# A change to a kernel

A Trainium2 kernel in raw Bass. Each change is traced through the code before it is run; then its result is given, and at the end why.

## The inputs

The reference program's inputs, by name, type and shape:

~~~text
x: float32 [8, 100, 256]
ctx_512: float32 [8, 361, 128]
L0_attn_Wk: float32 [256, 256]
L0_attn_bk: float32 [256]
L0_attn_Wv: float32 [256, 1024]
L0_attn_bv: float32 [1024]
L0_attn_Wf: float32 [1024, 256]
L0_attn_bf: float32 [256]
L0_xattn_Wq: float32 [256, 256]
L0_xattn_bq: float32 [256]
L0_xattn_Wk: float32 [128, 256]
L0_xattn_bk: float32 [256]
L0_xattn_Wv: float32 [128, 256]
L0_xattn_bv: float32 [256]
L0_ffn_W_shared: float32 [256, 256]
L0_ffn_b_shared: float32 [256]
L0_ffn_W_experts: float32 [8, 256, 256]
L0_ffn_b_experts: float32 [8, 256]
L0_ffn_W_router: float32 [8, 256]
L0_ffn_b_router: float32 [8]
L1_attn_w_qkv: float32 [768, 256]
L1_attn_w_proj: float32 [256, 256]
L1_attn_b_proj: float32 [256]
L1_xattn_Wq: float32 [256, 256]
L1_xattn_bq: float32 [256]
L1_xattn_Wk: float32 [128, 256]
L1_xattn_bk: float32 [256]
L1_xattn_Wv: float32 [128, 256]
L1_xattn_bv: float32 [256]
L1_xattn_Wo: float32 [256, 256]
L1_xattn_bo: float32 [256]
L1_ffn_centroids: float32 [8, 256]
L1_ffn_routing_bias: float32 [8]
L1_ffn_Wfc_r: float32 [8, 1024, 256]
L1_ffn_Wproj_r: float32 [8, 256, 1024]
L1_ffn_Wfc_sh: float32 [2, 1024, 256]
L1_ffn_Wproj_sh: float32 [2, 256, 1024]
L2_attn_w_qkv: float32 [256, 768]
L2_attn_b_qkv: float32 [768]
L2_attn_w_proj: float32 [256, 256]
L2_attn_b_proj: float32 [256]
L2_xattn_Wq: float32 [256, 1024]
L2_xattn_Wk: float32 [128, 1024]
L2_xattn_Wv: float32 [128, 1024]
L2_xattn_Wo: float32 [1024, 256]
L2_xattn_bo: float32 [256]
L2_ffn_w1_w: float32 [1024, 256]
L2_ffn_w1_s: float32 [1024]
L2_ffn_w2_w: float32 [1024, 256]
L2_ffn_w2_s: float32 [1024]
L2_ffn_h1_w: float32 [1024, 1024]
L2_ffn_h1_s: float32 [1024]
L2_ffn_h2_w: float32 [1024, 1024]
L2_ffn_h2_s: float32 [1024]
L2_ffn_w3_w: float32 [256, 1024]
L2_ffn_w3_s: float32 [256]
L3_attn_Wq: float32 [256, 256]
L3_attn_Wk: float32 [256, 64]
L3_attn_Wv: float32 [256, 64]
L3_attn_Wo: float32 [256, 256]
L3_xattn_Wq: float32 [256, 256]
L3_xattn_Wkv: float32 [512, 128]
L3_xattn_Wo: float32 [256, 256]
L3_ffn_gru_w_ih: float32 [3072, 256]
L3_ffn_gru_w_hh: float32 [3072, 1024]
L3_ffn_expr_w: float32 [1024, 256]
L3_ffn_ctx_w: float32 [1024, 256]
L3_ffn_ctx_b: float32 [1024]
L3_ffn_gate_w: float32 [8, 512, 256]
L3_ffn_up_w: float32 [8, 512, 256]
L3_ffn_down_w: float32 [8, 256, 512]
L3_ffn_shared_gate_w: float32 [512, 256]
L3_ffn_shared_up_w: float32 [512, 256]
L3_ffn_shared_down_w: float32 [256, 512]
~~~

## The kernel

This version passes the check below. Parts that the changes do not touch are left out, as marked.

~~~python
from contextlib import ExitStack, contextmanager
import numpy as np
import concourse.bass as bass
from concourse import mybir
F32 = mybir.dt.float32
I32 = mybir.dt.int32
ACT = mybir.ActivationFunctionType
ALU = mybir.AluOpType
AX = mybir.AxisListType.X
B, S, D, E = 8, 100, 256, 8
T = B * S
P = 128
C = D // P
NK, KR, KC = 361, 121, 3
# ... lines 15 to 23 left out
LAP = 10
LAPS = S // LAP
ROWS = LAP * B
TILES = -(-T // P)
CAP = -(-T // P) * P
# ... lines 29 to 36 left out
CONST, CONST_N = packing(("ident", P), ("rank", E), ("causal", S), ("window", S), ("cos", S), ("sin", S), ("m1", 4), ("m4", 4), ("ones", P),
# ... lines 38 to 74 left out
PAIR_TILES = (T * 2 + E * (P - 1)) // P
TWO_HALVES = [(0, 0), (1, 0), (0, 1), (1, 1)] + [(f, half) for f in range(2, 8) for half in range(2)]
class Count:
    def __init__(self, eng, sems):
        self.eng, self.sems = eng, sems
        self.before, self.now = dict(d_evac=2, a_evac=2), {}
        self.lap, self.per, self.parity = None, {}, {"d": 0, "a": 0}
    def add(self, key, n=1):
# ... lines 83 to 86 left out
    def value(self, key, n):
        value = self.before.get(key, 0) + n
        assert value > 0, (key, value)
        if self.lap is not None and self.per.get(key, 0):
            return self.lap * self.per[key] + value
# ... lines 92 to 97 left out
    def laps(self, laps, per):
# ... lines 99 to 101 left out
        with self.eng.Fori(0, laps) as lap:
            self.lap = lap
            yield lap
# ... lines 105 to 108 left out
        self.now, self.lap, self.per = {}, None, {}
def build(nc, dram, out):
    with ExitStack() as ctx:
# ... lines 112 to 119 left out
        arena = sb("arena", [P, ARENA])
        stats = sb("stats", [S, B, 8])
        rstd = sb("rstd", [S, 2 * B])
        idle = sb("idle", [S, 96])
# ... lines 124 to 138 left out
        region_rows = scratch("region_rows", (E * CAP, D + 1))
# ... lines 140 to 148 left out
        def cst(name):
            at, n = CONST[name]
            return const[:, at:at + n]
        ident, ones, ones8 = cst("ident"), cst("ones"), cst("ones8")[0:1, :]
# ... lines 153 to 229 left out
        gram = arena[0:ROWS, AT_WIH + 4096:AT_WIH + 4736].rearrange("p (c q) -> p c q", c=LAPS)
        gsq = arena[0:ROWS, 21400:22040].rearrange("p (c q) -> p c q", c=LAPS)
        dots = arena[0:ROWS, AT_WIH + 5376:AT_WIH + 5616].rearrange("p (q c e) -> p q c e", q=3, c=LAPS)
        pen = arena[0:S, AT_WIH + 5616:AT_WIH + 5632]
        tabs = arena[0:ROWS, 14300:14380].rearrange("p (c e) -> p c e", c=LAPS)
# ... lines 235 to 247 left out
        base_l = lap_block(ROWS, E)
# ... lines 249 to 251 left out
        tops_l = lap_block(ROWS, 2 * LAPS).rearrange("p (c k) -> p c k", c=LAPS)
        r_inv = lap_block(ROWS, LAPS * E).rearrange("p (c e) -> p c e", c=LAPS)
# ... lines 254 to 257 left out
        count_l = lap_block(1, 5 * E).rearrange("p (k e) -> p k e", k=5)
# ... lines 259 to 345 left out
        names = (
            "d_full", "d_evac", "a_full", "a_evac",
            "xn", "root_in", "root_out", "gate_d", "gate_e", "turn0", "turn1", "v_step", "a_step", "silu", "phase", "raw",
            "gates0", "gates1", "pre", "rz_done", "n_in", "n_done", "h_new", "h_turned", "xw0", "xw1", "l_x0", "l_x1", "l_whh",
# ... lines 350 to 353 left out
            "l_zero", "l_sorted", "l_held", "l_up0", "l_up1", "l_up2", "l_down0", "l_down1", "l_down2", "l_shared",
            "l_px0", "l_px1", "l_px2", "l_py0", "l_py1", "l_back0", "l_back1", "l_back2", "l_back3",
            "l_const", "l_scales", "l_x", "l_xb", "l_wv", "l_wf", "l_wa", "l_wb", "l_wc", "l_rb", "l_w2", "l_s0", "l_s1",
            "l_s2", "l_s3", "l_w3", "l_gru", "l_cw", "l_h0", "l_h1", "l_gu", "l_dn", "l_ew", "l_seen", "l_expr", "l_pad",
            "o_turn", "l_out")
        sem = {name: ctx.enter_context(nc.semaphore(name)) for name in names}
# ... lines 360 to 369 left out
        def before(table, ph, i, own=0):
# ... lines 371 to 406 left out
        def _(pe):
# ... lines 408 to 413 left out
            def evacuated(ring, unit=None):
                n.wait(ring + "_evac", n.got(ring + "_evac") if unit is None else unit)
# ... lines 416 to 865 left out
            nc.tensor.transpose(u[0:S, 0:S], cst("causal")[0:S, :], ident[0:S, 0:S]).then_inc(sem[full_], 1)
            stream("A")
            def turn_rest(ph):
# ... lines 869 to 871 left out
                evacuated("a")
# ... lines 873 to 905 left out
            def turn_pairs(stage, t):
                if stage == 0:
                    pe.wait_ge(sem["l_px%d" % (t % 3)], rows_of(0, t, 3))
                else:
                    pe.wait_ge(sem["l_pz%d" % (t % 5)], 16 * (t // 5 + 1))
                if t >= 2:
                    pe.wait_ge(sem["xt_evac"], stage * PAIR_TILES + t - 1)
                for kk in range(C):
                    rows = pair_x[:, t % 3, kk * P:kk * P + P] if stage == 0 else sorted_x[:, t % 5, kk * P:kk * P + P]
                    last = nc.tensor.transpose(banks[:, t % 2, kk * P:kk * P + P], rows, ident)
                last.then_inc(sem["xt_full"], 1)
# ... lines 917 to 931 left out
            def pairs_down(t, k):
                evacuated("a", k)
# ... lines 934 to 949 left out
            evacuated("a")
# ... lines 951 to 953 left out
            turn_pairs(0, 0)
            ups = []
            RING["a"] = 2
            for t in range(PAIR_TILES + 1):
                if t + 1 < PAIR_TILES:
                    turn_pairs(0, t + 1)
                if t < PAIR_TILES:
                    ups.append(pairs_up(t))
                if t >= 1:
                    pairs_down(t - 1, ups[t - 1])
# ... lines 964 to 966 left out
            evacuated("a")
# ... lines 968 to 977 left out
            evacuated("d")
            MARK["slots"] = []
            for i in range(16):
                source = h0T if i < 8 else h1T
                if i == 8:
                    evacuated("a")
# ... lines 984 to 987 left out
            evacuated("a")
# ... lines 989 to 1023 left out
            evacuated("a")
            evacuated("d")
            def gates(i, c, blocks, opens=False):
                for ub in blocks:
                    for j in range(4):
                        last = nc.tensor.matmul(banks[32 * j:32 * j + 32, 2 * c + i, 0:384].rearrange("p (g n) -> p g n", g=3),
                                                hT[:, 1 - i, 32 * ub:32 * ub + 32], whh[:, ub, j, :, c * P:(c + 1) * P],
                                                start=opens and ub == blocks[0], stop=ub == 7, skip_group_check=True)
                return last
            def rank_lap(lap, bank):
                pe.wait_ge(sem["picked"], lap + 1)
                chosen_l = work_l[:, 11, 0, :]
                nc.tensor.matmul(banks[0:ROWS, bank, 0:E], earlier_l, chosen_l, start=True, stop=True, skip_group_check=True)
                nc.tensor.matmul(banks[0:ROWS, bank, E:2 * E], ones[0:ROWS, 0:ROWS], chosen_l, start=True, stop=True, skip_group_check=True
                                 ).then_inc(sem["ranked"], 1)
            def step_of(i, turned):
                pe.wait_ge(sem["h_turned"], turned + 1)
                gates(i, 0, (0, 1, 2, 3), opens=True)
                gates(i, 1, (0, 1), opens=True)
                pe.wait_ge(sem["h_turned"], turned + 2)
                gates(i, 0, (4, 5, 6, 7)).then_inc(sem["gates0"], 1)
                gates(i, 1, (2, 3))
                gates(i, 1, (4, 5, 6, 7)).then_inc(sem["gates1"], 1)
            pe.wait_ge(sem["l_whh"], 16 * 32)
# ... lines 1048 to 1058 stand in the diff
            def gated_up(t):
                pairs_ready(1, t)
                for u_, ring in enumerate("ad"):
                    u, k = open_unit(ring)
                    for f in range(4):
                        for kk in range(C):
                            last = nc.tensor.matmul(u[:, f * P:f * P + P], gate_up_w[t % 3][:, u_, kk, f * P:f * P + P], pair_xT[:, t % 2, kk, :],
                                                    start=kk == 0, stop=kk == C - 1, skip_group_check=True)
                    full(ring, last)
                MARK["up1"].append(n.value("d_full", k))
                return k
            def gated_down(t, k):
                evacuated("d", k)
                pe.wait_ge(sem["l_down%d" % (t % 3)], load_of(1, t))
                u, k = open_unit("d")
                for f in range(4):
                    last = nc.tensor.matmul(u[:, 0:D], pair_h[:, t % 2, f, :], small_down_w[t % 3][:, f, :], start=f == 0, stop=f == 3)
                full("d", last)
                MARK["down1"].append(n.value("d_full", k))
            def gated_features(i):
                for u_, ring in enumerate("ad"):
                    f = i // 2
                    all_features(ring, [(gate_up_w[shared_slot][:, u_, kk, f * P:(f + 1) * P], XNT[:, kk, :]) for kk in range(C)], i % 2)
            pe.wait_ge(sem["l_up%d" % shared_slot], load_of(1, shared_slot))
            for i in range(5):
                gated_features(i)
            rank_lap(LAPS, 2)
# ... lines 1086 to 1096 stand in the diff
                if t < PAIR_TILES:
# ... lines 1098 to 1106 stand in the diff
        @block.scalar
        def _(act):
            n = Count(act, sem)
            def take():
                n.next("a_full")
                bank = RING["a"] + n.parity["a"]
                n.parity["a"] ^= 1
                n.add("a_evac")
                return banks[:, bank, :]
            def evac(dst, rows, cols, func=ACT.Copy, scale=1.0):
                nc.scalar.activation(dst, like(dst, take()[0:rows, 0:cols]), func, scale=scale).then_inc(sem["a_evac"], 1)
            def taken(*key):
                u, full_, evac_, value = unit_of(key)
                act.wait_ge(sem[full_], value)
                return u, evac_
            def evacuate(dst, rows, cols, *key, func=ACT.Copy, bias=0.0, scale=1.0):
                u, evac_ = taken(*key)
                nc.scalar.activation(dst, u[0:rows, 0:cols], func, bias=bias, scale=scale).then_inc(sem[evac_], 1)
            def group_work(ph, i, r):
                qA = mem[ph].get("qA")
# ... lines 1127 to 1346 left out
            with act.Fori(0, S // 2) as t:
# ... lines 1348 to 1357 left out
            def gated_features(i):
                u = take()
                if i >= 2:
                    n.wait("d_evac", gated + i - 1)
                nc.scalar.activation(silu3[:, i % 2, :], u[:, 0:HALF], ACT.Silu).then_inc(sem["a_evac"], 1)
            for i in range(8):
                gated_features(i)
# ... lines 1365 to 1374 left out
        def _(dve):
            n = Count(dve, sem)
            steps = [0]
            def step(ins):
                steps[0] += 1
                ins.then_inc(sem["v_step"], 1)
                dve.wait_ge(sem["v_step"], steps[0])
            def settle():
                step(nc.vector.memset(idle[:, 0:1], 0.0))
            signals = [1]
            def signal(key, by=1):
                signals[0] += 1
                nc.vector.memset(idle[:, signals[0]:signals[0] + 1], 0.0).then_inc(sem[key], by)
            @contextmanager
            def laps(count, per):
                dve.sem_clear(sem["v_step"])
                steps[0] = 0
                with n.laps(count, per) as lap:
                    yield lap
# ... lines 1394 to 1403 left out
                last.then_inc(sem["d_evac"], 1)
# ... lines 1405 to 1410 left out
            def inverse_root(y, x, t):
                step(nc.vector.tensor_scalar(x, x, EPS, None, ALU.add))
                step(nc.vector.tensor_scalar(y.bitcast(I32), x.bitcast(I32), 1, None, ALU.arith_shift_right))
                step(nc.vector.tensor_scalar(y.bitcast(I32), y.bitcast(I32), -1.0, float(0x5F3759DF), ALU.mult, ALU.add))
# ... lines 1415 to 1422 left out
            def pick_two(nb, value, score):
# ... lines 1424 to 1426 left out
                rank = cst("rank")[0:S, :].unsqueeze(1).to_broadcast([S, nb, E])
                hot = (8, 9)
                for r in range(2):
                    step(nc.vector.tensor_reduce(col(2), score, AX, ALU.max))
                    step(nc.vector.tensor_tensor(t(3), score, wide_(col(2)), ALU.is_equal))
                    step(nc.vector.tensor_tensor(t(4), t(3), rank, ALU.mult))
# ... lines 1433 to 1438 left out
            def shares(nb):
                t = lambda i: small[:, i, 0:nb, :]
                col = lambda i: small[:, i, 0:nb, 0:1]
                nc.vector.tensor_tensor(col(11), col(10), col(7), ALU.subtract).then_inc(sem["gate_d"], 1)
# ... lines 1443 to 1464 left out
            def statistics(b):
                step(nc.vector.bn_stats(stats[:, b, 0:6], X[:, b * D:(b + 1) * D]))
                step(nc.vector.bn_aggr(stats[:, b, 6:8], stats[:, b, 0:6]))
                if b % 4 == 3:
# ... lines 1469 to 1471 left out
                    nc.vector.tensor_scalar(y.bitcast(I32), y.bitcast(I32), -1.0, float(0x5F3759DF), ALU.mult, ALU.add
                                            ).then_inc(sem["known"], 1)
            rotations = [0]
            def rotated(dst, key, scale, shift):
                rotations[0] += 1
                turn_c, turn_s = turn[:, rotations[0] % 2, 0:4 * S], turn[:, rotations[0] % 2, 4 * S:]
                for part, (name, t) in enumerate((("cos", turn_c), ("sin", turn_s))):
                    u, _ = taken(*key, part)
                    table = cst(name).unsqueeze(1).to_broadcast([P, 4, S])
# ... lines 1481 to 1499 left out
            def tops_of(ph, i, c):
                kind, tops = kind_of(ph, i), mem[ph]["tops"]
                dve.wait_ge(sem["sc_full"], before(ROUNDS, ph, i, c + 1))
                if kind in ("first", "band", "causal"):
                    rows = banks[0:S, 0:4, 0:4 * S].rearrange("p j (c k) -> p j c k", c=4)
                    over = cst("window" if kind == "band" else "causal")[0:S, :].unsqueeze(1).unsqueeze(1).to_broadcast([S, 4, 4, S])
# ... lines 1506 to 1524 left out
            def mask_rows(ph, i, t):
                dve.wait_ge(sem["t_full"], before(TILES_OF, ph, i, t + 1))
                rows = banks[0:S, 4:6, 0:4 * S].rearrange("p j (c q) -> p j c q", c=4)
                table = cst("window")[0:S, :] if kind_of(ph, i) == "band" else causalT[:, :]
                over = table.unsqueeze(1).unsqueeze(1).to_broadcast([S, 2, 4, S])
                nc.vector.tensor_tensor(rows, rows, over, ALU.add).then_inc(sem["t_masked"], 1)
            def one_over(ph, u, row):
                m = mem[ph]
                step(nc.vector.transpose(m["sT"], u[:, 0:416]))
                step(nc.vector.reciprocal(m["rec"], m["sT"].rearrange("p (k e) -> p k e", e=32)[:, :, row]))
# ... lines 1535 to 1597 left out
            def wide_step(ph, i, r, e):
# ... lines 1599 to 1605 left out
                if 0 <= p + 1 < 8 * B:
# ... lines 1607 to 1609 left out
                    for jj in range(2):
                        row = Pw[:, (p + 1) % 4, jj, 0:NK]
                        last = nc.vector.tensor_scalar(row, row, peaks2[:, 2, (p + 1) % 4, jj:jj + 1], None, ALU.mult)
# ... lines 1613 to 1678 left out
            nc.vector.memset(stats[:, :, :], 0.0).then_inc(sem["d_evac"], 2)
# ... lines 1680 to 1682 left out
            dve.wait_ge(sem["l_x"], 16)
# ... lines 1684 to 1690 left out
            for b in range(4):
                last = nc.vector.tensor_scalar(XN[:, b * D:(b + 1) * D], X[:, b * D:(b + 1) * D], stats[:, b, 6:7],
                                               rstd[:, b:b + 1], ALU.subtract, ALU.mult)
# ... lines 1694 to 1702 left out
            def norm_rest(ph):
                ready = norms_before(ph, len(KINDS[ph]), 0) + 1
                inverse_root(rstd[:, 4:B], stats[:, 4:B, 7], rstd[:, B + 4:])
                for b in range(4, B):
                    last = nc.vector.tensor_scalar(XN[:, b * D:(b + 1) * D], X[:, b * D:(b + 1) * D], stats[:, b, 6:7],
                                                   rstd[:, b:b + 1], ALU.subtract, ALU.mult)
# ... lines 1709 to 1715 left out
            def sort_tables():
                rank = cst("rank")[0:S, :]
                nc.vector.tensor_scalar(earlier, cst("causal")[0:S, :], -1.0, None, ALU.is_lt)
                nc.vector.tensor_tensor(below, rank.unsqueeze(1).to_broadcast([S, E, E]), rank.unsqueeze(2).to_broadcast([S, E, E]), ALU.is_gt)
                nc.vector.tensor_scalar(steps_of, rank, float(P), -float(P), ALU.mult, ALU.add)
                for k in range(3):
                    last = nc.vector.tensor_scalar(tile_no[:, k * E:k * E + E], rank[0:1], -1.0, float(E * (k + 1)), ALU.mult, ALU.add)
# ... lines 1723 to 1725 left out
            def pairs_placed():
                u = take()
                count, tiles, first, end, base = (count8[:, k] for k in range(5))
                step(nc.vector.tensor_copy(count, u[0:S, B * E:B * E + E]))
                step(nc.vector.tensor_tensor(work8, count.unsqueeze(2).to_broadcast([S, E, E]), steps_of.unsqueeze(1).to_broadcast([S, E, E]),
# ... lines 1731 to 1734 left out
                step(nc.vector.tensor_scalar(base, first, float(P), None, ALU.mult))
# ... lines 1736 to 1746 left out
                step(nc.vector.tensor_scalar(tiles_f, tiles_f, float(E - 1), None, ALU.min))
                nc.vector.tensor_copy(tiles_i, tiles_f).then_inc(sem["tiles_known"], 1)
            def shared_rows(then=None, batches=range(B)):
                for b in batches:
                    xs = X[:, b * D:(b + 1) * D]
                    emptied(nc.vector.tensor_tensor(xs, xs, take()[0:S, 0:D], ALU.add))
                    if then is not None:
                        own()
                        then(b)
                own()
# ... lines 1757 to 1801 left out
            shared_rows()
            pair_tiles(0)
            pairs_back(0)
            shared_rows(statistics)
# ... lines 1806 to 1837 left out
            for i in range(2 * TILES):
# ... lines 1839 to 1843 left out
                if i == 0:
# ... lines 1845 to 1847 left out
                    signal("h_new", 2)
# ... lines 1849 to 1855 left out
            def step_of(i, at_):
                for c in range(2):
                    k = 2 * i + c + 1
                    us = slice(c * P, (c + 1) * P)
                    hn = banks[:, 2 * c + i, 2 * P:3 * P]
                    dve.wait_ge(sem["gates%d" % c], at_(2, i + 1))
                    if c == 0:
                        dve.wait_ge(sem["l_x%d" % i], at_(64, 64))
                    nc.vector.tensor_tensor(pre[:, c, :].rearrange("p (g n) -> p g n", g=2),
                                            banks[:, 2 * c + i, 0:2 * P].rearrange("p (g n) -> p g n", g=2),
                                            xin[:, i, 0:2, us], ALU.add).then_inc(sem["pre"], 1)
                    dve.wait_ge(sem["rz_done"], at_(4, k))
                    step(nc.vector.tensor_tensor(t1[:, us], rz[:, c, 0:P], hn, ALU.mult))
                    nc.vector.tensor_tensor(t1[:, us], t1[:, us], xin[:, i, 2, us], ALU.add).then_inc(sem["n_in"], 1)
                    step(nc.vector.tensor_tensor(zh[:, us], rz[:, c, P:2 * P], h[:, 1 - i, us], ALU.mult))
                    dve.wait_ge(sem["n_done"], at_(4, k))
                    step(nc.vector.tensor_tensor(cand[:, us], cand[:, us], omz[:, us], ALU.mult))
                    if c == 0:
                        dve.wait_ge(sem["l_h%d" % i], at_(64, 64))
                    nc.vector.tensor_tensor(h[:, i, us], cand[:, us], zh[:, us], ALU.add).then_inc(sem["h_new"], 1)
                    dve.wait_ge(sem["h_new"], at_(4, k + 2))
                    nc.vector.transpose(hT[:, i, us], h[:, i, us]).then_inc(sem["h_turned"], 1)
# ... lines 1878 to 1891 left out
                    dst = dots[:, (1, 2, 0)[k], chunk, :]
                    m = E
                    last = nc.vector.tensor_reduce(dst, into[:, 0:m * ED].rearrange("p (o e d) -> p o e d", o=1, d=ED), AX, ALU.add)
                else:
                    pair_products(k - 2, at_)
                    pair_sums(k - 2, chunk, at_)
            def pair_products(s_, at_):
                m = E - s_
                step(nc.vector.tensor_tensor(prod[:, at_, 0:m * ED], seen[:, 0:m * ED], seen[:, s_ * ED:], ALU.mult))
            def pair_sums(s_, chunk, at_):
                m = E - s_
                nc.vector.tensor_reduce(gram[:, chunk, s_:s_ + (m - 1) * (E + 1) + 1:E + 1],
                                        prod[:, at_, 0:m * ED].rearrange("p (o e d) -> p o e d", o=1, d=ED), AX, ALU.add)
            def lap_tables():
                rank = cst("rank")[0:ROWS, :]
                causal = cst("causal")[0:ROWS, :]
                step(nc.vector.tensor_scalar(earlier_l, causal[:, 0:ROWS], -1.0, None, ALU.is_lt))
                step(nc.vector.tensor_scalar(prod[:, 1, 0:S], causal, -1.0, None, ALU.is_gt))
                step(nc.vector.tensor_reduce(ids_f[:, 0:1], prod[:, 1, 0:S], AX, ALU.add))
                step(nc.vector.tensor_scalar(ids_f[:, 1:2], ids_f[:, 0:1], float(T - ROWS), None, ALU.add))
# ... lines 1912 to 1917 stand in the diff
                    last = nc.vector.tensor_scalar(tile_no_l[:, k * E:k * E + E], one, -1.0, float(E * (k + 1)), ALU.mult, ALU.add)
                step(last)
            def norms_of(chunk):
                x = dots[:, 0:2, chunk, :]
                y, t, z = roots_l[:, 0], roots_l[:, 1], roots_l[:, 2]
                step(nc.vector.tensor_scalar(z, x, 1e-30, None, ALU.max))
                step(nc.vector.tensor_scalar(y.bitcast(I32), z.bitcast(I32), 1, None, ALU.arith_shift_right))
                step(nc.vector.tensor_scalar(y.bitcast(I32), y.bitcast(I32), -1.0, float(0x5F3759DF), ALU.mult, ALU.add))
                for _ in range(3):
                    step(nc.vector.tensor_tensor(t, y, y, ALU.mult))
                    step(nc.vector.tensor_tensor(t, t, z, ALU.mult))
                    step(nc.vector.tensor_scalar(t, t, -0.5, 1.5, ALU.mult, ALU.add))
                    step(nc.vector.tensor_tensor(y, y, t, ALU.mult))
                step(nc.vector.tensor_tensor(t, x, y, ALU.mult))
            def scores_of(chunk):
                w = lambda i: work_l[:, i]
                inv = r_inv[:, chunk, :]
                step(nc.vector.tensor_scalar(w(2), roots_l[:, 1, 0], 1e-12, None, ALU.max))
                step(nc.vector.reciprocal(w(3), w(2)))
                step(nc.vector.tensor_copy(inv, w(3)))
# ... lines 1938 to 1946 left out
            def top_of(chunk, r):
                w = lambda i: work_l[:, i]
                rank = cst("rank")[0:ROWS, :].unsqueeze(1)
# ... lines 1950 to 1952 left out
                step(nc.vector.tensor_tensor(w(4), w(3), rank, ALU.mult))
# ... lines 1954 to 1961 left out
            def lap_placed(lap, bank):
                dve.wait_ge(sem["ranked"], lap)
                step(nc.vector.tensor_tensor(place_l, banks[0:ROWS, bank, 0:E], base_l, ALU.add))
                step(nc.vector.tensor_tensor(base_l, base_l, banks[0:ROWS, bank, E:2 * E], ALU.add))
                for k in range(2):
                    step(nc.vector.tensor_tensor(work_l[:, 10, 0], place_l, work_l[:, 8 + k, 0], ALU.mult))
                    step(nc.vector.tensor_reduce(rows_fl[:, k:k + 1], work_l[:, 10, 0], AX, ALU.add))
                step(nc.vector.tensor_scalar(ids_f, ids_f, float(ROWS), None, ALU.add))
                dve.wait_ge(sem["l_sorted"], 32 * lap + (16 * 16 - 32))
                step(nc.vector.tensor_copy(row_ids, ids_f))
                nc.vector.tensor_copy(rows_il, rows_fl).then_inc(sem["placed"], 1)
            signal("seen_used")
            with dve.Fori(0, LAP // 2) as t:
                for i in range(2):
                    step_of(i, lambda a, b_: a * t + b_)
# ... lines 1977 to 1981 left out
            with dve.Fori(1, LAPS) as lap:
                chunk = bass.ds(lap - 1, 1)
                for k in range(LAP):
                    step_of(k % 2, lambda a, b_: (a * LAP // 2) * lap + (a * (k // 2) + b_))
                    if k == 0:
                        dve.wait_ge(sem["l_seen"], 16 * lap)
                        dots_of(1, chunk, 0)
                    if k == 1:
                        dots_of(2, chunk, 1)
                    if k == 2:
                        settle()
                        norms_of(chunk)
                    if k == 3:
                        scores_of(chunk)
                        dots_of(8, chunk, 0)
                    if k == 4:
                        top_of(chunk, 0)
                        dots_of(7, chunk, 1)
                    if k == 5:
                        top_of(chunk, 1)
                        lap_chosen()
                        dots_of(6, chunk, 0)
                    if k == 6:
# ... lines 2005 to 2018 stand in the diff
                settled()
            last_lap = slice(LAPS - 1, LAPS)
            dve.wait_ge(sem["l_seen"], 16 * (LAPS - 1 + 5))
            dots_of(1, last_lap, 0)
            dots_of(2, last_lap, 1)
            def gated_features(i):
                n.next("a_evac")
                emptied(nc.vector.tensor_tensor(h3[:, i // 2, i % 2 * HALF:i % 2 * HALF + HALF], take()[:, 0:HALF], silu3[:, i % 2, :], ALU.mult))
            gated_features(0)
            settle()
            norms_of(last_lap)
            gated_features(1)
            scores_of(last_lap)
            gated_features(2)
            top_of(last_lap, 0)
            gated_features(3)
            top_of(last_lap, 1)
            lap_chosen()
# ... lines 2037 to 2046 stand in the diff
            step(nc.vector.tensor_reduce(first, square_l, AX, ALU.add))
            step(nc.vector.tensor_tensor(end, first, tiles, ALU.add))
            step(nc.vector.tensor_tensor(tiles_cl, end.unsqueeze(1).to_broadcast([1, 24, E]), tile_no_l.unsqueeze(2).to_broadcast([1, 24, E]), ALU.is_le))
            step(nc.vector.tensor_tensor(tiles_pl, tiles_cl, tiles.unsqueeze(1).to_broadcast([1, 24, E]), ALU.mult))
            passed, expert, region = tiles_fl[:, 0], tiles_fl[:, 1], tiles_fl[:, 2]
            step(nc.vector.tensor_reduce(expert, tiles_cl, AX, ALU.add))
            step(nc.vector.tensor_reduce(passed, tiles_pl, AX, ALU.add))
            step(nc.vector.tensor_scalar(expert, expert, float(E - 1), None, ALU.min))
            step(nc.vector.scalar_tensor_tensor(region, expert, float(CAP // P), tile_no_l, ALU.mult, ALU.add))
            step(nc.vector.tensor_tensor(region, region, passed, ALU.subtract))
# ... lines 2057 to 2064 stand in the diff
            t7 = tabs.rearrange("p c e -> p (c e)")
            def penalty(t):
                if t < 5:
                    dots_of(t + 3, last_lap, t % 2)
                if t == 4:
                    dots_of(8, last_lap, 1)
                    dots_of(9, last_lap, 0)
                if t == 5:
                    settle()
                    for s_ in range(1, E):
                        m = E - s_
                        last = nc.vector.tensor_copy(gram[:, :, E * s_:E * s_ + (m - 1) * (E + 1) + 1:E + 1],
                                                     gram[:, :, s_:s_ + (m - 1) * (E + 1) + 1:E + 1])
                    step(nc.vector.tensor_copy(gram[:, :, 0:E * E:E + 1], dots[:, 0]))
                    step(nc.vector.tensor_tensor(g4, g4, r_inv.unsqueeze(3).to_broadcast([ROWS, LAPS, E, E]), ALU.mult))
                if t == 6:
                    step(nc.vector.tensor_tensor(g4, g4, r_inv.unsqueeze(2).to_broadcast([ROWS, LAPS, E, E]), ALU.mult))
                    step(nc.vector.tensor_scalar(gram[:, :, 0:E * E:E + 1], gram[:, :, 0:E * E:E + 1], -1.0, None, ALU.add))
                    step(nc.vector.tensor_tensor(gsq, gram, gram, ALU.mult))
                    nc.vector.tensor_reduce(t7, sums_of(gsq), AX, ALU.add).then_inc(sem["root_in"], 1)
                if t == 9:
                    dve.wait_ge(sem["root_out"], 1)
                    step(nc.vector.tensor_scalar(tabs, tabs, 1e-12, None, ALU.max))
                    step(nc.vector.reciprocal(tabs, tabs))
                    step(nc.vector.tensor_tensor(gr, gr, t7.unsqueeze(2).to_broadcast([ROWS, LAPS * E, E]), ALU.mult))
                if t == 10:
                    step(nc.vector.tensor_tensor(gsq, gram, gram, ALU.mult))
                    nc.vector.tensor_reduce(pen[0:ROWS, 8:9], gsq.rearrange("p c q -> p (c q)"), AX, ALU.add).then_inc(sem["pen_in"], 1)
                if t == 13:
                    dve.wait_ge(sem["pen_full"], 1)
                    dve.wait_ge(sem["l_tops"], 32)
                    step(nc.vector.tensor_scalar(pen[:, 9:10], banks[0:S, 3, 0:1], 1.0 / T, 1.0, ALU.mult, ALU.add))
                    step(nc.vector.tensor_scalar(tops_back, tops_back, pen[:, 9:10], None, ALU.mult))
                    nc.vector.tensor_tensor(small[:, 11, :, 0], tops_back[:, :, 1], tops_back[:, :, 0], ALU.subtract).then_inc(sem["gate_d"], 1)
                    n.add("gate_d")
                if t == 17:
                    col = lambda i: small[:, i, :, 0:1]
                    n.next("gate_e")
# ... lines 2103 to 2110 stand in the diff
        @block.gpsimd
        def _(pool):
            steps = [0]
            def step(ins):
                steps[0] += 1
                ins.then_inc(sem["g_step"], 1)
                pool.wait_ge(sem["g_step"], steps[0])
            def norm_group(ph, s, g):
                pool.wait_ge(sem["known"], norms_before(ph, s, g) + 1)
                four = slice(4 * g, 4 * g + 4)
                x, y, t = stats[:, four, 7], rstd[:, four], rstd[:, B + 4 * g:B + 4 * g + 4]
                for _ in range(3):
                    step(nc.gpsimd.tensor_tensor(t, y, y, ALU.mult))
                    step(nc.gpsimd.tensor_tensor(t, t, x, ALU.mult))
                    step(nc.gpsimd.tensor_scalar(t, t, -0.5, 1.5, ALU.mult, ALU.add))
                    step(nc.gpsimd.tensor_tensor(y, y, t, ALU.mult))
                for b in range(4 * g, 4 * g + 4):
                    last = nc.gpsimd.tensor_scalar(XN[:, b * D:(b + 1) * D], X[:, b * D:(b + 1) * D], stats[:, b, 6:7],
                                                   rstd[:, b:b + 1], ALU.subtract, ALU.mult)
                last.then_inc(sem["ln"], 1)
# ... lines 2131 to 2202 left out
            for lap in range(1, LAPS + 1):
                pool.wait_ge(sem["placed"], lap + 1)
                pool.wait_ge(sem["l_src"], 32 * lap)
# ... lines 2206 to 2215 left out
        def _(sp):
# ... lines 2217 to 2220 left out
            sp.dma_start(*x_halves[0]).then_inc(sem["l_x"], 16)
# ... lines 2222 to 2286 left out
                    sp.wait_ge(sem["d_full"], MARK["shared3_up"])
# ... lines 2288 to 2292 left out
            def load_down(stage, t):
                if t == 1 and stage == 0:
                    sp.wait_ge(sem["d_full"], MARK["shared1_down"])
                if t >= 3:
                    sp.wait_ge(sem["d_full"], MARK["down%d" % stage][t - 3])
                experts, n_ = ((pjs, 2048), (dns, 1024))[stage]
                sp.dma_start(words(down_at[stage][t % 3], n_), experts[bass.ds(expert_of(stage, t), 1)].rearrange("o p n -> (o p) n")
                             if t < PAIR_TILES else experts[E + 1]).then_inc(sem["l_down%d" % (t % 3)], 16)
# ... lines 2301 to 2307 left out
            def tile_transfers(stage, last):
                sp.wait_ge(sem["tiles_known"], stage + 1)
                for t in range(2):
                    load_up(stage, t)
                    load_down(stage, t)
                sp.wait_ge(sem["l_sorted"], 16 * 16 * (stage + 1))
                for t in range(3):
                    load_rows(stage, t)
                for t in range(PAIR_TILES + 2):
                    if t + 2 <= last:
                        load_up(stage, t + 2)
                    if t + 3 < PAIR_TILES:
                        load_rows(stage, t + 3)
                    if t + 2 <= last:
                        load_down(stage, t + 2)
                    if t >= 2:
                        store_rows(stage, t - 2)
            region_tiles = region_rows.rearrange("(t p) w -> t p w", p=P)
            def load_sorted(t):
                if t >= 5:
                    sp.wait_ge(sem["xt_full"], PAIR_TILES + t - 4)
                    sp.wait_ge(sem["l_pv%d" % ((t - 5) % 2)], rows_of(0, t - 5, 2))
                at_ = sp.value_load(region_il[0:1, t:t + 1], min_val=0, max_val=E * CAP // P - 1)
                sp.dma_start(sorted_x[:, t % 5], region_tiles[bass.ds(at_, 1)].rearrange("o p w -> (o p) w")).then_inc(sem["l_pz%d" % (t % 5)], 16)
# ... lines 2332 to 2344 stand in the diff
                        load_sorted(t + 3)
                    load_down(1, t + 2)
                    if t == 3:
                        sp.dma_start(top_rows.rearrange("(c p) k -> p c k", p=ROWS), tops_l).then_inc(sem["l_tops"], 16)
                    if t == 5:
                        sp.wait_ge(sem["l_tops"], 16)
                        sp.dma_start(tops_back, top_rows.rearrange("(s b) k -> s b k", b=B)).then_inc(sem["l_tops"], 16)
                for i in range(2):
                    sp.wait_ge(sem["l_pv%d" % i], rows_of(0, PAIR_TILES - 2 + i, 2))
                for g in range(4):
                    for k in range(2):
                        rows = pair_vals[1 + k * T:1 + (k + 1) * T].rearrange("(s b) d -> s b d", b=B)
                        sp.dma_start(pair_back[:, 2 * g:2 * g + 2, k], rows[:, 2 * g:2 * g + 2]).then_inc(sem["l_fin%d" % g], 16)
            gus = dram["gu"].rearrange("(e p) n -> e p n", e=E3)
            dns = dram["dn"].rearrange("(e p) n -> e p n", e=E3)
            tile_transfers(0, PAIR_TILES)
            sp.wait_ge(sem["phase"], 2)
            load(arena[:, AT_W12:AT_W12 + 2048], "w1", "l_w2")
            load(arena[:, AT_W12 + 2048:AT_W12 + 4096], "w2", "l_w2")
            blank_at = WA["r_a_bv"][0]
# ... lines 2365 to 2406 left out
            def load_x(row, i):
                for j in range(4):
                    src_ = x_rows[bass.ds(row, 1), j].rearrange("o b g u -> (o b) g u")
                    sp.dma_start(xin[32 * j:32 * j + B, i], src_).then_inc(sem["l_x%d" % i], 16)
            def store_h(row, i):
                for j in range(4):
                    sp.dma_start(by_group[bass.ds(row, 1), j].rearrange("o b u -> (o b) u"), h[32 * j:32 * j + B, i, :]
                                 ).then_inc(sem["l_h%d" % i], 16)
            seen_rows = history.rearrange("(c s) b g -> c (s b) g", s=LAP)
            expr_rows = shown.rearrange("(c p) g -> c p g", p=ROWS)
            load_whh(parts[0:8])
            for i in range(2 * TILES):
                rows = min(P, T - i % TILES * P)
                later = i - TILES + 1
                sp.wait_ge(sem["a_evac"], MARK["xw"]["a_evac"] + (3 * i + 3 if later <= 0 else 3 * TILES + later))
                sp.wait_ge(sem["d_evac"], MARK["xw"]["d_evac"] + (3 * i + 3 if later <= 0 else 3 * TILES + later) + (i > 0))
                if later <= 0:
                    sp.dma_start(xw[i * P:i * P + rows, :], xw_out[0:rows, i % 2, :]).then_inc(sem["xw%d" % (i % 2)], 16)
                    load_whh(parts[8 + 4 * i:12 + 4 * i])
                else:
                    at_ = (i - TILES) * P
                    sp.dma_start(shown[at_:at_ + rows, :], xw_out[0:rows, i % 2, 0:G]).then_inc(sem["xw%d" % (i % 2)], 16)
                if i == 0:
                    load(pre_on, "ew", "l_ew")
                if i == 3:
                    for k in range(2):
                        load_x(k, k)
            sp.dma_start(xw[T:T + 2 * B, :], xw_out[0:2 * B, 0, :]).then_inc(sem["l_pad"], 16)
            sp.wait_ge(sem["l_pad"], 16)
# ... lines 2436 to 2444 stand in the diff
            def load_sources(chunk, lap):
                sp.wait_ge(sem["l_sorted"], 32 * lap + (16 * 16 - 32))
                for k in range(2):
                    sp.dma_start(row_src[:, k, 0:D], xn_chunks[chunk].rearrange("o p d -> (o p) d")).then_inc(sem["l_src"], 16)
            sp.wait_ge(sem["l_xnr"], 16)
# ... lines 2450 to 2480 stand in the diff
                sp.wait_ge(sem["phase"], 5 + g)
                sp.dma_start(out[4 * g:4 * g + 4].rearrange("b s d -> s b d"), X[:, 4 * g * D:4 * g * D + 4 * D].rearrange("s (b d) -> s b d", b=4)
                             ).then_inc(sem["l_out"], 16)
            sp.wait_ge(sem["l_out"], 32)
def rows_first(w):
    k, m = w.shape
    return np.ascontiguousarray(w.reshape(k // P, P, m).transpose(1, 0, 2).reshape(P, -1))
def pad_heads(w):
    w = w.reshape(-1, H, HD)
    out = np.zeros((w.shape[0], H, 32), w.dtype)
    out[:, :, :HD] = w
    return out.reshape(w.shape[0], H * 32)
def columns(bias):
    return np.ascontiguousarray(bias.reshape(-1, P).T)
def pack(where, total, parts):
    out = np.zeros((P, total), np.float32)
    for name, (at, m) in where.items():
        a = parts[name]
        a = a.reshape(1, -1) if a.ndim == 1 else a
# ... lines 2500 to 2502 left out
def constants():
# ... lines 2504 to 2513 left out
    return dict(
        ident=np.eye(P, dtype=np.float32), rank=np.tile(E - np.arange(E, dtype=np.float32), (P, 1)),
# ... lines 2516 to 2584 left out
~~~

## The check

Each version is built for the chip and then run in the instruction-level simulator with its race detector on. The run must end, and the outputs must be finite and agree with the reference within bounds. A version can fail by a data race, a semaphore race, a deadlock, NaN or inf, wrong values, a read of memory that it has not written, or a refusal by the build. The simulator fills memory that was never written with NaN and refuses most reads of bytes that still belong to an earlier tile.

## Change 1, to the kernel above

~~~diff
--- before.py
+++ after.py
@@ -1048,11 +1048,13 @@
             with pe.Fori(0, LAP // 2) as t:
                 for i in range(2):
                     step_of(i, 4 * t + 2 * i)
-            with pe.Fori(1, LAPS) as lap:
-                for k in range(LAP):
-                    step_of(k % 2, 2 * LAP * lap + 2 * k)
-                    if k == 6:
-                        rank_lap(lap, 4)
+            for lap in range(1, LAPS):
+                with pe.Fori(0, LAP // 2 - 1) as t:
+                    for i in range(2):
+                        step_of(i, 4 * t + (2 * LAP * lap + 2 * i))
+                rank_lap(lap, 4)
+                for i in range(2):
+                    step_of(i, 2 * LAP * lap + 2 * (LAP - 2) + 2 * i)
             def penalty_sum():
                 pe.wait_ge(sem["pen_in"], 1)
                 nc.tensor.matmul(banks[0:S, 3, 0:1], ones[0:ROWS, 0:S], pen[0:ROWS, 8:9], start=True, stop=True).then_inc(sem["pen_full"], 1)
@@ -1086,11 +1088,13 @@
             for i in range(5, 8):
                 gated_features(i)
             MARK["shared3_up"] = n.value("d_full", n.got("d_full"))
-            turn_pairs(1, 0)
-            ups = []
             def held_rows(batches):
                 for b in batches:
                     tokens("d", [(h3[:, f, b:T:B], held_down[:, f, :]) for f in range(4)], D)
+            pe.wait_ge(sem["l_held"], 16)
+            held_rows(range(4))
+            turn_pairs(1, 0)
+            ups = []
             for t in range(PAIR_TILES + 1):
                 if t + 1 < PAIR_TILES:
                     turn_pairs(1, t + 1)
@@ -1098,9 +1102,6 @@
                     ups.append(gated_up(t))
                 if t == 11:
                     penalty_sum()
-                if t == PAIR_TILES:
-                    pe.wait_ge(sem["l_held"], 16)
-                    held_rows(range(4))
                 if t >= 1:
                     gated_down(t - 1, ups[t - 1])
             held_rows(range(4, B))
@@ -1912,6 +1913,7 @@
                 step(nc.vector.tensor_scalar(ids_f[:, 0:1], ids_f[:, 0:1], float(-ROWS), None, ALU.add))
                 step(nc.vector.tensor_scalar(base_l, rank, -float(CAP), float(E * CAP), ALU.mult, ALU.add))
                 one = rank[0:1]
+                nc.vector.tensor_scalar(count_l[:, 4], one, -float(CAP), float(E * CAP), ALU.mult, ALU.add)
                 nc.vector.tensor_tensor(below_l, one.unsqueeze(1).to_broadcast([1, E, E]), one.unsqueeze(2).to_broadcast([1, E, E]), ALU.is_gt)
                 nc.vector.tensor_scalar(steps_l, one, -float(P), float(E * P), ALU.mult, ALU.add)
                 for k in range(3):
@@ -2005,14 +2007,13 @@
                         dots_of(3, chunk, 1)
                         dots_of(9, chunk, 0)
                     if k == 7:
-                        lap_placed(lap, 4)
                         pair_products(3, 1)
-                    if k == 8:
                         pair_sums(3, chunk, 1)
                         pair_products(2, 0)
-                        step(nc.vector.memset(idle[:, 0:1], 0.0))
                         nc.vector.memset(idle[:, 0:1], 0.0).then_inc(sem["seen_used"], 1)
+                    if k == 8:
                         pair_sums(2, chunk, 0)
+                        lap_placed(lap, 4)
                     if k == 9:
                         dve.wait_ge(sem["l_expr"], 16 * lap + 16)
                         dots_of(0, bass.ds(lap, 1), 1)
@@ -2037,10 +2038,8 @@
             signal("scored")
             gated_features(4)
             lap_placed(LAPS, 2)
-            gated_features(5)
             count, tiles, first, end = (count_l[:, k] for k in range(4))
-            step(nc.vector.scalar_tensor_tensor(count, cst("rank")[0:1, :], float(CAP), base_l[0:1], ALU.mult, ALU.add))
-            step(nc.vector.tensor_scalar(count, count, -float(E * CAP), None, ALU.add))
+            step(nc.vector.tensor_tensor(count, base_l[0:1], count_l[:, 4], ALU.subtract))
             step(nc.vector.tensor_tensor(square_l, count.unsqueeze(2).to_broadcast([1, E, E]), steps_l.unsqueeze(1).to_broadcast([1, E, E]), ALU.is_gt))
             step(nc.vector.tensor_reduce(tiles, square_l, AX, ALU.add))
             step(nc.vector.tensor_tensor(square_l, below_l, tiles.unsqueeze(1).to_broadcast([1, E, E]), ALU.mult))
@@ -2057,8 +2056,8 @@
             step(nc.vector.tensor_scalar(region, region, float(E * CAP // P - 1), None, ALU.min))
             step(nc.vector.tensor_copy(expert_il, expert))
             nc.vector.tensor_copy(region_il, region).then_inc(sem["tiles_known"], 1)
-            gated_features(6)
-            gated_features(7)
+            for i in range(5, 8):
+                gated_features(i)
             g4 = gram.rearrange("p c (e f) -> p c e f", e=E)
             gr = gram.rearrange("p c (e f) -> p (c e) f", e=E)
             sums_of = lambda a: a.rearrange("p c (e f) -> p (c e) f", e=E)
@@ -2103,8 +2102,7 @@
                     step(nc.vector.tensor_scalar(col(2), col(12), 1.0, None, ALU.add))
                     step(nc.vector.reciprocal(col(5), col(2)))
                     step(nc.vector.tensor_tensor(col(7), col(12), col(5), ALU.mult))
-                if t == PAIR_TILES - 1:
-                    shared_rows(batches=range(4))
+            shared_rows(batches=range(4))
             pair_tiles(1, penalty)
             shared_rows(batches=range(4, B))
             pairs_back(1, lambda g: phase_over() if g % 2 else None)
@@ -2332,13 +2330,13 @@
             def region_transfers():
                 sp.wait_ge(sem["tiles_known"], 2)
                 load_up(1, 0)
-                load_down(1, 0)
                 sp.wait_ge(sem["l_sorted"], 16 * 16 + 32 * LAPS)
                 load_sorted(0)
+                load_down(1, 0)
+                load_sorted(1)
                 load_up(1, 1)
+                load_sorted(2)
                 load_down(1, 1)
-                load_sorted(1)
-                load_sorted(2)
                 for t in range(PAIR_TILES - 2):
                     load_up(1, t + 2)
                     if t + 3 < PAIR_TILES:
@@ -2436,9 +2434,10 @@
             sp.wait_ge(sem["xw0"], 16 * TILES)
             sp.wait_ge(sem["xw1"], 16 * TILES)
             sp.dma_start(expr, expr_rows[0]).then_inc(sem["l_expr"], 16)
-            def transfers_of(row, i, at_):
+            def transfers_of(row, i, at_, more=True):
                 sp.wait_ge(sem["n_in"], at_(4, 2 * i + 2))
-                load_x(row + 2, i)
+                if more:
+                    load_x(row + 2, i)
                 sp.wait_ge(sem["h_new"], at_(4, 2 * i + 4))
                 store_h(row, i)
             xn_chunks = xn_rows.rearrange("(c p) d -> c p d", p=ROWS)
@@ -2450,31 +2449,34 @@
             with sp.Fori(0, LAP // 2) as t:
                 for i in range(2):
                     transfers_of(2 * t + i, i, lambda a, b_: a * t + b_)
-            with sp.Fori(1, LAPS) as lap:
+            def lap_transfers(lap, last):
                 for i in range(2):
                     sp.wait_ge(sem["l_h%d" % i], 64 * LAP // 2 * lap + 64)
                 sp.wait_ge(sem["seen_used"], lap)
                 sp.dma_start(seen, seen_rows[bass.ds(lap - 1, 1)].rearrange("o p g -> (o p) g")).then_inc(sem["l_seen"], 16)
-                for k in range(LAP):
-                    transfers_of(LAP * lap + k, k % 2, lambda a, b_: (a * LAP // 2) * lap + (a * (k // 2) + b_))
+                for k in range(LAP - 1 if last else LAP):
+                    transfers_of(LAP * lap + k, k % 2, lambda a, b_: (a * LAP // 2) * lap + (a * (k // 2) + b_), more=not last or k < LAP - 2)
                     if k == 2:
                         load_sources(bass.ds(lap - 1, 1), lap)
                     if k == LAP // 2:
                         sp.wait_ge(sem["expr_used"], lap)
                         sp.dma_start(expr, expr_rows[bass.ds(lap, 1)].rearrange("o p g -> (o p) g")).then_inc(sem["l_expr"], 16)
+            with sp.Fori(1, LAPS - 1) as lap:
+                lap_transfers(lap, False)
+            lap_transfers(LAPS - 1, True)
             sp.wait_ge(sem["seen_used"], LAPS)
             sp.wait_ge(sem["l_h0"], 64 * (S // 2 + 1))
             sp.wait_ge(sem["l_h1"], 64 * (S // 2))
             early = ROWS - B
             sp.dma_start(seen[0:early], seen_rows[LAPS - 1][0:early]).then_inc(sem["l_seen"], 16)
+            for i in range(2):
+                sp.wait_ge(sem["l_x%d" % i], 64 * (S // 2))
+            sp.wait_ge(sem["h_new"], 2 * S + 2)
             for j in range(4):
                 sp.dma_start(seen[early:ROWS, 256 * j:256 * j + 256], h[32 * j:32 * j + B, 1, :]).then_inc(sem["l_seen"], 16)
             sp.wait_ge(sem["h_turned"], 2 * S + 2)
             sp.dma_start(words(up_at[1][shared_slot], 2048), gus[E]).then_inc(sem["l_up%d" % shared_slot], 16)
             sp.dma_start(words(held_at, 1024), dns[E]).then_inc(sem["l_held"], 16)
-            sp.wait_ge(sem["l_h1"], 64 * (S // 2 + 1))
-            for i in range(2):
-                sp.wait_ge(sem["l_x%d" % i], 64 * (S // 2 + 1))
             load_sources(slice(LAPS - 1, LAPS), LAPS)
             region_transfers()
             for g in range(2):
~~~

### Trace

1. The hunks, in diff order.
   - PE lap loop: the `Fori(1, LAPS)` becomes a Python loop holding a `Fori(0, 4)`, `rank_lap(lap, 4)` and two more steps. It touches `h_turned`, `picked`, `ranked` and banks 0-4.
   - PE shared part: `held_rows(range(4))`, with the `l_held` wait, moves from `t == PAIR_TILES` to directly after the gated features. It touches the `d` ring and `h3`.
   - DVE `lap_tables`: a new write of `count_l[:, 4]`.
   - DVE lap: `lap_placed` moves from k=7 to k=8, and `seen_used` moves from k=8 to k=7.
   - DVE tail: `gated_features(5)` moves after the tile tables, and `count` is now one subtraction.
   - DVE `shared_rows(batches=range(4))` moves ahead of `pair_tiles`.
   - SP: `region_transfers` is reordered.
   - SP: the last lap is peeled, with fewer loads and stores. The last eight rows of `seen` come from `h`, and some waits move.

2. PE loop values. The old argument is `2 * LAP * lap + 2 * k`. The new one is `4 * t + (2 * LAP * lap + 2 * i)` with k = 2t+i.
   - For lap 1, t=0 gives 20 and 22, t=3 gives 32 and 34, and the tail `2 * LAP * lap + 2 * (LAP - 2) + 2 * i` gives 36 and 38.
   - For lap 5 the first value is 100. For lap 9 the tail is 196 and 198, so the last wait is `h_turned` >= 200.
   - These match the old values for k = 0..9.

3. Can `rank_lap` after k=7 block against DVE?
   - It waits `picked` >= lap+1. `lap_chosen` runs on DVE at k=5, before DVE needs the gates of k=8.
   - DVE's `lap_placed(lap, 4)` now sits after step k=8, whose `gates` come after `rank_lap` on PE. The `ranked` >= lap wait is therefore fed.
   - Bank 4 is outside `2 * c + i` (0..3). DVE reads it before the next lap's `picked`, so it is not rewritten early.
   - This closes without a cycle.

4. Does the earlier `seen_used` let SP overwrite `seen` while it is read?
   - At k=7 the last reader is `pair_products(2, 0)`, a `step`, which waits for its completion before the memset signals. `pair_products(3, 1)` is a `step` too.
   - `pair_sums` reads only `prod`. `pair_sums(2, chunk, 0)` at k=8 reads a product already waited for.
   - `prod[:, 1]` is next written by `dots_of(0, ..., 1)` at k=9, with many waited steps after `pair_sums(3, ...)`. This closes.

5. Scatter ordering with the later `lap_placed`.
   - It still waits `l_sorted` >= `32 * lap + 224` before writing `row_ids` and `rows_il`.
   - SP's `load_sources` in lap 2 waits for 288, which is the lap 1 scatter. That scatter needs only `placed` and `l_src` from lap 1.
   - SP may stall there, but `placed` of lap 1 was issued before the end of that lap, so the stall ends.

6. `count_l[:, 4]`: the allocation is `lap_block(1, 5 * E)` viewed with k=5, so row 4 exists.
   - Its value `-CAP*rank + E*CAP` is the starting `base_l`, and `count = base_l - count_l[:, 4]` equals the old `CAP*rank + base_l - E*CAP`.
   - The write is followed by `step(last)` and by many waited steps before the read. It is closed.

7. SP last lap.
   - `load_x`: one initial load plus one per step, with k=8 and k=9 of lap 9 omitted, gives 50 per slot, so `l_x` = 64*50 = 3200. The new wait is `64 * (S // 2)` = 3200. DVE's last wait is 320*9 + 256 + 64 = 3200.
   - `store_h`: k=9 is omitted. The largest `l_h1` demanded is 3200, one short of the former full total of 3264. DVE's last `l_h1` wait is also 3200.
   - The `seen` tail is read from `h[..., 1, :]` after `h_new` >= 202, which is the old `at_(4, 2 * i + 4)` at lap 9, k=9: 180+16+6 = 202. That is the final write of `h`.
   - The DRAM read takes only rows `0:early`, so the unwritten last history row is not read there. It is closed.

8. `region_transfers`: `load_sorted(0..2)` has t < 5 and no extra wait, and it follows the `l_sorted` wait. Slots t%5 are 0, 1 and 2. The later `load_up` and `load_down` only change place.
   - DVE's `shared_rows(batches=range(4))` now takes four `d` units before `pair_tiles`. PE produces those four before `gated_up(0)`, so the orders agree.

9. Who writes what the moved `held_rows` reads? It multiplies `h3[:, f, b:T:B]` for f = 0..3.
   - Each such stride covers the whole of T, both halves of each f.
   - DVE writes `h3[:, i // 2, i % 2 * HALF:i % 2 * HALF + HALF]` for i = 0..7. Tile i=7 fills the second half of f=3.
   - Those writes are signalled through `emptied`, which frees the `d` unit.

10. Does PE wait for i=7 before batch 0?
    - The printed lines between are `gated_features(5..7)`, the `MARK`, `pe.wait_ge(sem["l_held"], 16)` and `held_rows(range(4))`. `l_held` is only the DMA of weights.
    - The `d` ring holds two units: `before` is `d_evac=2`, the initial memset adds 2, and banks go by parity. Number the gated units g..g+7. Batch 0 takes unit g+8 in the bank of g+6, so reusing the bank demands only the evacuation of i=6.
    - Batch 1 takes the bank of i=7 and does wait for it, but batch 0 comes first.

11. Could another order cover i=7?
    - ACT's `n.wait("d_evac", gated + i - 1)` guards `silu3`, not PE.
    - In the old place, `held_rows` came after many `gated_down` calls, each with `evacuated("d", k)` on units later than i=7, which covered the writes. The move drops that cover. Elsewhere explicit `evacuated(...)` lines stand ahead of dependent work, and none stands here.
    - The move of `gated_features(5)` past the tile tables puts 5, 6 and 7 back to back on DVE just before this. When i=6 signals, i=7 (400 columns) is only starting. PE's f=3 matmul of batch 0 can read its half while DVE writes.
    - The bodies of `tokens` and `open_unit` are left out. Only an unseen full evacuation wait in them would close this. The Trainium skill says in its architecture overview that the engines run independently and unsynchronised access to the same memory is a real hazard.

12. Weighing: loop counts, `seen_used`, the peeled lap and the table arithmetic all close. The remaining place is `held_rows` batch 0 against DVE's write of `h3[:, 3, HALF:]` by `gated_features(7)`, ordered on the printed lines only up to i=6. The forecast is an SBUF data race, reported ahead of any wrong number it may cause.

Verdict before the run: it fails with a data race (chance of passing: 22 in 100).

### Result

The version failed with a data race.

~~~text
RaceCondition: Single-core race (core 0)
WRITE(arena) without proper synchronization with prior op READ(arena) which is PE instruction #12831, but this WRITE is only synchronized with PE instructions through #12827.
Prior Instruction I-10872 :  PE Matmult out=[dt.float32@banks_set+2560:[[4096, 100], [1, 256]]] in=[dt.float32@arena_set+9984:[[43400, 128], [1, 256]], dt.float32@arena_set+12640:[[43400, 128], [8, 100]]] start_tensor_calc=False stop_tensor_calc=True tile_size=(128, 128) tile_position=(0, 0)  update:S[d_full]++1
Current Instruction I-17898 : DVE TensorTensor wait:S[d_full]>=99 out=[dt.float32@arena_set+13040:[[43400, 128], [1, 400]]] in=[dt.float32@banks_set+2048:[[4096, 128], [1, 400]], dt.float32@arena_set+13840:[[43400, 128], [1, 400]]] op=AluOpType.mult  update:S[d_evac]++1
~~~

## Trying a fix

Steps 9 to 12 found this: PE's read I-10872 is batch 0, `f` = 3 (12640, step 8), and DVE's write I-17898 at 13040 is `gated_features(7)`. PE must await that `d_evac` before `held_rows(range(4))`; the existing `evacuated("d")` idiom does so without undoing the move.

~~~diff
--- before.py
+++ after.py
@@ -1093,4 +1093,5 @@
                     tokens("d", [(h3[:, f, b:T:B], held_down[:, f, :]) for f in range(4)], D)
             pe.wait_ge(sem["l_held"], 16)
+            evacuated("d")
             held_rows(range(4))
             turn_pairs(1, 0)
~~~

All eight gated units have been opened when PE reaches the wait, so it should cover the multiply of i=7, whose own completion raises `d_evac`. DVE needs nothing later from PE to get there, so no cycle appears. The remaining risk is hidden behind the first fault: four `d` units now precede the pair tiles, and a left-out wait on a fixed `d_evac` count would likely be four short. Passing is the likelier outcome. Chance of passing: 77 in 100.

The patched version passed the check.

The run confirms that waiting for the latest `d_evac` ends the reported race and that no second fault stops the check; the patched version was not run on a chip. The patch cures the fault. It gives up the overlap of batch 0's f = 0..2 matmuls with DVE's last gated multiply. The forecast's unit count four short was a guess at left-out lines, and no race of that kind was reported. The bodies of `got` and `wait` in `Count` are left out, so that the added wait counts the unit of i=7 rests on lines not shown; the pass bears it out. The other hunks were not tested alone.

## Why change 1 failed

The deciding rule comes from the code's semaphores: a reuse wait on a ring of two banks orders PE only after the unit that last held that bank, while a consumer of `h3` needs the newest DVE write to the bytes that it reads. Before the change, `gated_down` waited with `evacuated("d", k)` on later units, which protected these lines. Engines meet only through semaphores, so a chip could read stale `h3` too (not run).

The trace in hindsight. Step 10 decided it: reusing the bank of i=6 demands only that evacuation. Step 11 named the half of f=3 that the message then showed.

In step 1, the copy of the last eight rows of `seen` from `h` is not part of the change: the diff prints those lines as unchanged, and the waits ahead of and behind them differ. In step 7, "one short" means one store, which is 64 counts.

Numbers that hold on a recount, though the race does not turn on them: 196 and 198 in step 2, and 3200 for `l_x` and `l_h1` and 180 + 16 + 6 = 202 in step 7.

Steps 10 and 11 rested on the left-out bodies of `tokens` and `open_unit`; the message settles that no full evacuation wait hides there. Step 4 used the left-out part of `dots_of`. The patched version passes with the peeled lap, the `seen_used` move and the table arithmetic unchanged.

To carry over. When a consumer is moved earlier on its engine, check that some wait covers the last producer write it reads: a two-bank ring's reuse wait covers only the evacuations up to the unit before last.
